# A change to a kernel

A Trainium2 kernel in raw Bass for eight cores. Each change is traced through the code before it is run; then its result is given, and at the end why.

## The inputs

From the reference program:

~~~python
kernel_name = 'mk_prb_d1_jaxref_2048_6486e7'
def setup_inputs(seed: int = 0):
    np.random.seed(seed)
    _w = jnp.asarray
    def _L0_attn_setup():
        import jax, jax.numpy as jnp
        import numpy as np
        D_MODEL = 2048
        NUM_HEADS = 16
        NUM_GROUPS = 4
        HEAD_DIM = D_MODEL // NUM_HEADS
        ROPE_THETA = 10000.0
        def apply_rope(x):
            B, S, H, Dh = x.shape
            inv_freq = 1.0 / ROPE_THETA ** (jnp.arange(0, Dh, 2, dtype=jnp.float32) / Dh)
            pos = jnp.arange(S, dtype=jnp.float32)
            ang = pos[:, None] * inv_freq[None, :]
            cos = jnp.cos(ang)[None, :, None, :]
            sin = jnp.sin(ang)[None, :, None, :]
            x1 = x[..., 0::2]
            x2 = x[..., 1::2]
            r1 = x1 * cos - x2 * sin
            r2 = x1 * sin + x2 * cos
            return jnp.stack([r1, r2], axis=-1).reshape(B, S, H, Dh)
        key = jax.random.key(seed)
        kx, kq, kk, kv, ko = jax.random.split(key, 5)
        B, S = (4, 4096)
        x = jax.random.normal(kx, (B, S, D_MODEL), dtype=jnp.float32)
        init = 0.02
        Wq = jax.random.normal(kq, (D_MODEL, D_MODEL), dtype=jnp.float32) * init
        Wk = jax.random.normal(kk, (D_MODEL, D_MODEL), dtype=jnp.float32) * init
        Wv = jax.random.normal(kv, (D_MODEL, D_MODEL), dtype=jnp.float32) * init
        Wo = jax.random.normal(ko, (D_MODEL, D_MODEL), dtype=jnp.float32) * init
        return {'x': x, 'Wq': Wq, 'Wk': Wk, 'Wv': Wv, 'Wo': Wo}
    _L0_attn_in = _L0_attn_setup()
    def _L0_ffn_setup():
        import jax, jax.numpy as jnp
        import numpy as np
        DIM = 2048
        HID = 5632
        ZERO_POINT = 128.0
        def _qlinear(x, wq, scale):
            W = (wq.astype(jnp.float32) - ZERO_POINT) * scale[:, None]
            return jnp.einsum('bsd,hd->bsh', x, W)
        key = jax.random.key(seed)
        ks = jax.random.split(key, 7)
        B, S = (4, 2048)
        sg = jax.random.uniform(ks[1], (HID,)) * (0.02 / np.sqrt(DIM)) + 0.0001
        su = jax.random.uniform(ks[3], (HID,)) * (0.02 / np.sqrt(DIM)) + 0.0001
        sd = jax.random.uniform(ks[5], (DIM,)) * (0.02 / np.sqrt(HID)) + 0.0001
        return {'x': jax.random.normal(ks[0], (B, S, DIM), dtype=jnp.float32), 'wq_gate': jax.random.randint(ks[2], (HID, DIM), 0, 256, dtype=jnp.int32), 's_gate': sg, 'wq_up': jax.random.randint(ks[4], (HID, DIM), 0, 256, dtype=jnp.int32), 's_up': su, 'wq_down': jax.random.randint(ks[6], (DIM, HID), 0, 256, dtype=jnp.int32), 's_down': sd}
    _L0_ffn_in = _L0_ffn_setup()
    _d = {
        "L0_attn_x": _L0_attn_in["x"],
        "L0_attn_Wq": _L0_attn_in["Wq"],
        "L0_attn_Wk": _L0_attn_in["Wk"],
        "L0_attn_Wv": _L0_attn_in["Wv"],
        "L0_attn_Wo": _L0_attn_in["Wo"],
        "L0_ffn_wq_gate": _L0_ffn_in["wq_gate"],
        "L0_ffn_s_gate": _L0_ffn_in["s_gate"],
        "L0_ffn_wq_up": _L0_ffn_in["wq_up"],
        "L0_ffn_s_up": _L0_ffn_in["s_up"],
        "L0_ffn_wq_down": _L0_ffn_in["wq_down"],
        "L0_ffn_s_down": _L0_ffn_in["s_down"],
    }
    _x0 = _d["L0_attn_x"]
    _d["L0_attn_x"] = jax.random.normal(jax.random.fold_in(jax.random.key(seed), 1), (2, 8192, 2048), dtype=_x0.dtype)
    del _x0
    return _d
~~~

## The kernel

This version passes the check below. Parts that the changes do not touch are left out, as marked.

~~~python
import numpy as np
import contextlib
import ml_dtypes
import concourse.bass as bass
import concourse.mybir as mybir
from concourse.bass_utils import run_bass_kernel_spmd
F32 = mybir.dt.float32
BF16 = mybir.dt.bfloat16
U8 = mybir.dt.uint8
AF = mybir.ActivationFunctionType
ALU = mybir.AluOpType
AX = mybir.AxisListType
# ... lines 13 to 17 left out
NCH = 2
NGRP = CH // 8
NBAT = NGRP // 4
# ... lines 21 to 24 left out
KB = 1024
# ... lines 26 to 28 left out
AHEAD = 4
X1A, X2B, DAB, S1, SA, SB, S2 = range(7)
D1, D7, D2, D5, D6 = range(5)
class Unit:
    def __init__(self, kind, c, u, i, nj):
        self.kind = kind
# ... lines 35 to 45 left out
        un = Unit(kind, c, len(units), n[kind], nj)
# ... lines 47 to 69 left out
def build_program():
# ... lines 71 to 75 left out
    dwo = nc.dram_tensor("wo", [8, 128, 4096], BF16, kind="ExternalInput").ap()
# ... lines 77 to 90 left out
    def at(name, shape, dt, o):
        k = names[name] = names.get(name, 0) + 1
        return nc.alloc_sbuf_tensor_at(f"{name}_{k}", shape, dt, offset=BASE + o)
    X7 = at("X7", [128, 7 * 4096], BF16, 0)
    Qb = at("Qb", [128, 16384], BF16, 56 * KB)
    Vb = at("Vb", [128, 16384], BF16, 88 * KB)
    Kb = at("Kb", [128, 16384], BF16, 120 * KB)
    xbuf = [at("xbuf", [128, 2048], F32, o * KB) for o in (56, 64, 72, 80, 120, 128, 136, 144)]
    xn_b = [at("xn_b", [128, 2048], BF16, (88 + 4 * k) * KB) for k in range(4)]
    TX = at("TX", [128, 8192], BF16, 104 * KB)
    xpre = at("xpre", [128, 2048], F32, 188 * KB)
    xpre_n = at("xpre_n", [128, 2048], BF16, 188 * KB)
    xn_l = [at("xn_l", [128, 2048], BF16, o * KB) for o in (24, 28, 32, 36, 140, 144, 148, 16)]
    attn = [at("attn", [128, 8192], BF16, (120 + 16 * k) * KB) for k in range(2)]
# ... lines 105 to 112 stand in the diff
        "fz": [at("raw", [128, 6144], BF16, o * KB) for o in (140, 167)],
    }
    DF = {
        "all": [at("wdf", [128, 5120], BF16, o * KB) for o in (160, 178)],
# ... lines 117 to 123 stand in the diff
           (at("sta", [128, 2048], F32, 188 * KB), 0, 1024, 512)]
    G = at("gate", [128, 2048], BF16, 188 * KB)
    ST = [at("st", [128, 2048], F32, o * KB) for o in (0, 8)]
# ... lines 127 to 133 stand in the diff
        t = at(name, shape, dt, m)
        m += nbytes
        return t
    eye_f = ata("eye_f", [128, 128], F32, 512)
    eye_b = ata("eye_b", [128, 128], BF16, 256)
# ... lines 139 to 151 left out
    ri4 = ata("ri4", [128, 12], F32, 48)
    assert BASE + m <= 229376 - 512, f"sbuf over budget: {BASE + m}"
    pq = nc.alloc_psum_tensor("pq", [128, 2048], F32)
    p3 = pq[:, 1536:2048]
    pb4 = nc.alloc_psum_tensor("pb4", [128, 1024], BF16)
    pb5 = nc.alloc_psum_tensor("pb5", [128, 1024], BF16)
    pb6 = nc.alloc_psum_tensor("pb6", [128, 1024], BF16)
    pb7 = nc.alloc_psum_tensor("pb7", [128, 1024], BF16)
# ... lines 160 to 171 stand in the diff
    s_eye = sem("s_eye")
    s_scl = sem("s_scl")
# ... lines 174 to 203 left out
    v_c = sem("v_c")
    a_qe = sem("a_qe")
# ... lines 206 to 211 left out
    p_tp = sem("p_tp")
    v_y = sem("v_y")
# ... lines 214 to 227 stand in the diff
    PER = len(UNITS) // NCH
    GU0 = 24
    WO0 = GU0 + 2 * AHEAD
    EF0 = WO0 + 8
    FA0 = EF0 + 2 * (GP[0] - AHEAD)
    FZ0 = PER - 8
    EIGHT = list(range(GU0, WO0)) + list(range(EF0, PER))
    TILES = (0, 4, 1, 5, 2, 6, 3, 7)
    BLOCKS = [(b % 2) * 16 + b // 2 for b in range(NBAT)]
    def stage(un):
        return un.kind if un.kind in ("fa", "fz") else "all"
    def raw_of(un):
        return RAW[stage(un)][un.u % 2]
    def df_of(un):
# ... lines 242 to 255 stand in the diff
        return t[:, o:o + 512]
    def parts(place):
        t, first, far, near = place
        return view(t, first, [[far, 2], [near, 2], [1, 512]])
    def loads(un):
        k = un.u - un.c * PER
        if un.ct < 0:
            return un.c * 16 + (k // 2 + 1 if k < GU0 else GU0 // 2 + (k - WO0) // 2 + 1)
        return un.c * len(EIGHT) // 2 + EIGHT.index(k) // 2 + 1
    def view(t, off, dims):
        row = t[:].ap[0][0]
        return bass.AP(t, off, [[row, 128]] + dims)
    def operand(un, name, j):
        if un.kind in ("qkv", "gate", "up"):
# ... lines 270 to 279 stand in the diff
            return 7 * j + name
        if j < AHEAD:
            return 4 * j + name if name < SA else 16 + 3 * j + name - SA
# ... lines 283 to 295 left out
    def diff(un, k, j):
        o = (k * un.nj + j) * 128
        return df_of(un)[:, o:o + 128]
    def qkv_dst(un, b, tb):
        ob = 2 * un.pr + b
        slot = PERM[ob] if un.mat == 0 else ob
        return DST[un.mat][:].rearrange("p (g s i) -> p g s i", s=NH, i=8)[:, tb * 64:(tb + 1) * 64, slot, :]
    def by8(ap):
        return ap.rearrange("p (g i) -> p g i", i=8)
    def issue_x(e, k, half):
        rows = TILES[k] * 128 + 64 * half
        e.dma_start(xbuf[k][64 * half:64 * half + 64, :], dx[rows:rows + 64, :]).then_inc(s_x[k], 16)
    def sync_program(e):
# ... lines 309 to 326 left out
        def store_ahead(i):
            e.wait_ge(a_pn, i + 1)
# ... lines 329 to 334 stand in the diff
                e.wait_ge(v_c, 6 * un.u + 6)
                e.dma_start(scr_parts(un), parts(STW[0])).then_inc(s_do[0], 16)
            else:
                e.wait_ge(a_we, 2 * un.i + 2)
                e.wait_ge(v_c, 6 * un.u + 6)
                e.dma_start(scr_parts(un), parts(STW[1])).then_inc(s_do[1], 16)
        def load_last(un):
# ... lines 342 to 347 left out
            else:
                e.wait_ge(p_prod, 7 * (un.c * PER + FZ0))
# ... lines 350 to 362 left out
        for c in range(NCH):
            base = c * PER
            if c == 0:
                for k in range(8):
                    issue_x(e, k, 0)
                load_raw(UNITS[base])
                load_raw(UNITS[base + 1])
                load_ahead(0)
            for k in range(2, GU0):
                load_raw(UNITS[base + k])
                if c == 0 and k % 2 == 1 and k < 18:
# ... lines 374 to 379 stand in the diff
                if k + 2 < 8:
                    load_raw(UNITS[base + WO0 + k + 2])
                store_partial(UNITS[base + WO0 + k])
            load_last(UNITS[base + FZ0])
            load_last(UNITS[base + FZ0 + 1])
# ... lines 385 to 405 left out
    def gpsimd_program(e):
# ... lines 407 to 412 left out
        def load_raw(un):
            u = un.u
            k = u - un.c * PER
            if k in (FA0, FA0 + 1):
                e.wait_ge(p_prod, 7 * (un.c * PER + EF0))
# ... lines 418 to 420 left out
            elif k == FZ0:
                e.wait_ge(p_prod, 7 * (un.c * PER + FA0 + 8))
# ... lines 423 to 428 left out
            elif un.kind == "up":
                src = dwu[GOFF[un.g] + un.j]
# ... lines 431 to 451 stand in the diff
            if un.g == 0 and un.op == 0:
                e.wait_ge(s_do[0], 16 * 4 * (un.c + 1))
                e.wait_ge(s_do[1], 16 * 4 * (un.c + 1))
            e.dma_start(scr_parts(un), parts(STA[k]), accum_op=ALU.add).then_inc(s_acc[k], 16)
        for c in range(NCH):
            base = c * PER
            load_raw(UNITS[base + EIGHT[0]])
# ... lines 459 to 473 stand in the diff
        def wait_b(w):
            if w.kind == "qkv":
                e.wait_ge(a_qe, 2 * w.i + 1)
            elif w.kind == "wo":
# ... lines 478 to 486 left out
        def wait_c(w):
            if w.kind == "qkv":
                e.wait_ge(a_qe, 2 * w.i + 2)
# ... lines 490 to 493 left out
            elif w.kind == "up":
                e.wait_ge(v_a, 4 * w.i + 2)
            elif w.kind == "fa":
                e.wait_ge(a_f, 4 * w.i + 2)
# ... lines 498 to 523 stand in the diff
                wait_b(w)
            if un.ct >= 0:
                e.wait_ge(a_ct, un.ct + 1)
# ... lines 527 to 532 stand in the diff
                e.wait_ge(v_xs, 5 * un.c + 2)
# ... lines 534 to 541 stand in the diff
                    e.wait_ge(v_y, 2 * w.i + 1)
            if k == 0:
# ... lines 544 to 551 stand in the diff
            if un.kind == "fz" and un.op > 0:
# ... lines 553 to 579 stand in the diff
                last = UNITS[c * PER + 15]
                e.wait_ge(a_qe, 2 * last.i + 2)
                e.wait_ge(v_c, 6 * last.u + 6)
# ... lines 583 to 586 left out
            for j in range(4):
                g = b * 4 + j
# ... lines 589 to 595 stand in the diff
                e.wait_ge(a_qe, 2 * last.i + 2)
# ... lines 597 to 626 stand in the diff
            e.wait_ge(v_f, 4 * un.i + 4)
            for h, bank, tiles in ((0, BAh[s], (2, 1)), (1, pb7[:], (0, 3))):
                if h == 1:
                    e.wait_ge(v_y, 2 * un.i)
                for j in range(4):
                    for b in range(2):
                        o = tiles[b] * 512 + j * 128
                        ins = e.transpose(bank[:, j * 256 + b * 128:j * 256 + (b + 1) * 128], ot[:, o:o + 128], eye_b[:])
                ins.then_inc(p_tp, 1)
        e.wait_ge(v_const, 4)
        for c in range(NCH):
            for i in range(8):
                n = 8 * c + i
                for h in range(2):
# ... lines 641 to 651 left out
                    elif c > 0:
                        e.wait_ge(v_y, 16 * c - 2)
                        if i == 1 and h == 1:
                            e.wait_ge(v_c, 6 * PER * c)
                    src = xn_b[n % 4] if c == 0 else xn_l[i]
                    for j in range(8):
                        kc = h * 8 + j
                        ins = e.transpose(pb[:, j * 128:(j + 1) * 128], src[:, kc * 128:(kc + 1) * 128], eye_b[:])
# ... lines 660 to 674 left out
    def vector_program(e):
        def diffs(un):
# ... lines 677 to 683 left out
            if k < 2:
                e.wait_ge(p_prod, 7 * PER * un.c)
# ... lines 686 to 691 left out
            e.tensor_tensor(view(df, 0, [[n, 3], [1, n]]), view(raw, 0, [[n, 3], [1, n]]),
                            view(raw, 3 * n, [[0, 3], [1, n]]), ALU.subtract).then_inc(v_df, 1)
            e.tensor_tensor(view(df, 3 * n, [[n, 2], [1, n]]), view(raw, n, [[n, 2], [1, n]]),
                            view(raw, 0, [[0, 2], [1, n]]), ALU.subtract).then_inc(v_df, 1)
        def unit(un):
# ... lines 697 to 717 stand in the diff
                e.wait_ge(s_scr[un.op % 2], 16 * (i // 2 + 1))
                ot, st = OT[un.op % 2], ST[un.op % 2]
# ... lines 720 to 723 left out
            e.tensor_tensor(s4[:], s4[:], BB[s], ALU.subtract).then_inc(v_c, 1)
            h0, h1 = 2 * (GOFF[un.g] + un.j), 2 * (GOFF[un.g] + un.j) + 1
            o0, o1 = 2 * un.op, 2 * un.op + 1
            if un.kind == "up":
                e.wait_ge(a_g, 4 * i + 4)
                if un.g == 0 and un.j < AHEAD:
                    e.wait_ge(p_av, NBAT * un.c + 6 * un.j + 4)
                if un.g == 0 and un.j == AHEAD:
                    e.wait_ge(s_do[1], 16 * 4 * (un.c + 1))
                e.scalar_tensor_tensor(act(un, SB, un.j), BB[s], suT[:, h0:h0 + 1], G[:, 0:512],
                                       ALU.mult, ALU.mult).then_inc(v_a, 1)
# ... lines 735 to 742 stand in the diff
                if un.g == 0 and un.j < AHEAD:
                    e.wait_ge(p_av, NBAT * un.c + 6 * un.j + 6)
                e.scalar_tensor_tensor(act(un, S2, un.j), BC[s], suT[:, h1:h1 + 1], G[:, 512:1024],
                                       ALU.mult, ALU.mult).then_inc(v_a, 1)
# ... lines 747 to 754 stand in the diff
            e.wait_ge(v_c, 6 * u + 3)
            if un.kind == "qkv":
                e.tensor_tensor(qkv_dst(un, 0, 0), by8(s4[:]), by8(BA[s]), ALU.add).then_inc(v_c, 1)
            elif un.kind == "wo":
                e.tensor_tensor(part(STW[un.op % 2], 2), s4[:], BA[s], ALU.add).then_inc(v_c, 1)
            else:
                e.tensor_tensor(s4[:], s4[:], BA[s], ALU.add).then_inc(v_c, 1)
            if un.kind == "up":
                e.wait_ge(v_c, 6 * u + 5)
                e.scalar_tensor_tensor(act(un, X1A, un.j), s4[:], suT[:, h0:h0 + 1], G[:, 1024:1536],
                                       ALU.mult, ALU.mult).then_inc(v_a, 1)
            if un.kind == "fz":
                e.wait_ge(v_c, 6 * u + 5)
                e.scalar_tensor_tensor(ot[:, 1024:1536], s4[:], sdT[:, o0:o0 + 1], st[:, 1024:1536],
# ... lines 769 to 784 stand in the diff
                                       ALU.mult, ALU.mult).then_inc(v_a, 1)
                e.wait_ge(v_a, 4 * i + 4)
                if un.g == 0 and un.j < AHEAD:
                    e.wait_ge(p_av, NBAT * un.c + 8 * un.j + 7)
                e.tensor_tensor(act_pair(un, S1, SA, un.j), act_pair(un, SB, S2, un.j),
                                act_twice(un, X1A, un.j), ALU.add).then_inc(v_as, 1)
                e.wait_ge(v_as, 3 * i + 1)
                e.tensor_tensor(act_pair(un, SB, S2, un.j), act_pair(un, SB, S2, un.j),
                                act_twice(un, X2B, un.j), ALU.add).then_inc(v_as, 1)
                e.tensor_tensor(act(un, DAB, un.j), act(un, X1A, un.j), act(un, X2B, un.j),
                                ALU.subtract).then_inc(v_as, 1)
            if un.kind == "fz":
# ... lines 797 to 817 stand in the diff
            e.wait_ge(p_tp, 2 * un.i + 1)
            e.tensor_tensor(XR[k][:, 0:1024], BAh[s], XR[k][:, 0:1024], ALU.add).then_inc(v_y, 1)
            e.wait_ge(p_tp, 2 * un.i + 2)
            e.tensor_tensor(XR[k][:, 1024:2048], pb7[:], XR[k][:, 1024:2048], ALU.add).then_inc(v_y, 1)
        def stats_ahead(i):
# ... lines 823 to 825 left out
            for j in range(4):
                ins = e.bn_stats(bn6[:, 24 * sl + 6 * j:24 * sl + 6 * j + 6], xpre[:, 512 * j:512 * (j + 1)])
            ins.then_inc(v_bn, 1)
# ... lines 829 to 832 left out
        def scale_ahead(i):
# ... lines 834 to 836 left out
            e.reciprocal(rstd[:, sl:sl + 1], stdt[:, sl:sl + 1]).then_inc(v_rc, 1)
            e.wait_ge(v_rc, n + 1)
            e.tensor_scalar(nmr[:, sl:sl + 1], mv2[:, 2 * sl:2 * sl + 1], rstd[:, sl:sl + 1], -1.0,
                            ALU.mult, ALU.mult).then_inc(v_nmr, 1)
# ... lines 841 to 843 left out
        for c in range(NCH):
            def stats(i):
# ... lines 846 to 850 left out
                for j in range(4):
                    ins = e.bn_stats(bn6[:, 24 * sl + 6 * j:24 * sl + 6 * j + 6], xbuf[n][:, 512 * j:512 * (j + 1)])
# ... lines 853 to 875 left out
            def x_sum(name):
                x1a, x2b = X7[:, X1A * 4096:(X1A + 1) * 4096], X7[:, X2B * 4096:(X2B + 1) * 4096]
                x1b, x2a = TX[:, 0:4096], TX[:, 4096:8192]
# ... lines 879 to 885 left out
                elif name == SA:
                    e.tensor_tensor(dst, x1a, x2a, ALU.add).then_inc(v_xs, 1)
                elif name == DAB:
                    if c > 0:
                        e.wait_ge(p_tp, 16 * c)
                    e.tensor_tensor(dst, x1a, x2b, ALU.subtract).then_inc(v_xs, 1)
                elif name == S2:
                    if c > 0:
                        e.wait_ge(s_y[1], 32 * 4 * c)
                    e.tensor_tensor(dst, x2a, x2b, ALU.add).then_inc(v_xs, 1)
                else:
                    e.tensor_tensor(dst, x1a, x1b, ALU.add).then_inc(v_xs, 1)
# ... lines 898 to 905 left out
            else:
                for i in range(8):
# ... lines 908 to 910 left out
                    if i == 5:
                        diffs(UNITS[c * PER])
            x_sum(SB)
            x_sum(SA)
            x_sum(DAB)
            x_sum(S2)
            x_sum(S1)
# ... lines 918 to 924 stand in the diff
            if c + 1 == NCH:
                add_rows(UNITS[(c + 1) * PER - 1])
    def scalar_program(e):
# ... lines 928 to 954 left out
                e.wait_ge(v_c, 6 * w.u + 6)
        def unit(un):
# ... lines 957 to 963 stand in the diff
                n = 8 + k // 2
# ... lines 965 to 967 left out
            e.wait_ge(p_prod, 7 * u + 1)
# ... lines 969 to 988 stand in the diff
                e.activation(xpre_n[:], xpre[:], AF.Identity, bias=nmr[:, sl:sl + 1],
                             scale=rstd[:, sl:sl + 1]).then_inc(a_pn, 1)
            if un.kind == "qkv":
                e.wait_ge(v_c, 6 * u + 3)
                e.activation(qkv_dst(un, 0, 1), by8(BB[s]), AF.Copy).then_inc(a_qe, 1)
# ... lines 994 to 996 left out
                e.activation(qkv_dst(un, 1, 0), by8(BC[s]), AF.Copy).then_inc(a_qe, 1)
# ... lines 998 to 1000 left out
            if un.kind == "wo":
                st = STW[un.op % 2]
                if un.op >= 2 or un.c > 0:
                    e.wait_ge(s_do[un.op % 2], 16 * (i // 2))
                e.wait_ge(v_c, 6 * u + 3)
# ... lines 1006 to 1018 stand in the diff
                    e.wait_ge(v_a, 4 * i)
                if un.g == 0 and un.j == AHEAD:
                    e.wait_ge(s_do[0], 16 * 4 * (un.c + 1))
                if un.g == 1 and un.j == 0:
# ... lines 1023 to 1040 stand in the diff
                o0, o1 = 2 * un.op, 2 * un.op + 1
                st = STA[un.op % 2]
# ... lines 1043 to 1045 left out
                e.activation(part(st, 0), BB[s], AF.Copy, scale=sdT[:, o0:o0 + 1]).then_inc(a_f, 1)
                e.wait_ge(v_c, 6 * u + 4)
                e.activation(part(st, 1), BC[s], AF.Copy, scale=sdT[:, o1:o1 + 1]).then_inc(a_f, 1)
# ... lines 1049 to 1051 left out
                e.activation(part(st, 2), s4[:], AF.Copy, scale=sdT[:, o0:o0 + 1]).then_inc(a_f, 1)
                e.wait_ge(v_c, 6 * u + 6)
                e.activation(part(st, 3), s1[:], AF.Copy, scale=sdT[:, o1:o1 + 1]).then_inc(a_f, 1)
        def exponentials(c, b):
# ... lines 1056 to 1074 stand in the diff
                    issue_x(e, i, 1)
                e.wait_ge(v_const, 3)
            def evict_xnt(i):
# ... lines 1078 to 1086 left out
                e.activation(dst, PBQ[(2 * i) % 4].rearrange("p (k t) -> p k t", t=128), AF.Copy).then_inc(a_xnt, 1)
            if c == 0:
                for i in range(8):
# ... lines 1090 to 1096 left out
                    for h in range(2):
                        e.activation(xn_b[sl][:, h * 1024:(h + 1) * 1024], xbuf[n][:, h * 1024:(h + 1) * 1024], AF.Identity,
                                     bias=nmr[:, sl:sl + 1], scale=rstd[:, sl:sl + 1]).then_inc(a_xn, 1)
# ... lines 1100 to 1135 left out
def kernel(L0_attn_x, L0_attn_Wq, L0_attn_Wk, L0_attn_Wv, L0_attn_Wo,
# ... lines 1137 to 1139 left out
    wq, wk, wv, wo, wg, wu, wd = _prep_weights(
# ... lines 1141 to 1167 left out
~~~

## The check

Each version is built for the chip and then run in the instruction-level simulator with its race detector on. The run must end, and the outputs must be finite and agree with the reference within bounds. A version can fail by a data race, a semaphore race, a deadlock, NaN or inf, wrong values, a read of memory that it has not written, or a refusal by the build. The simulator fills memory that was never written with NaN and refuses most reads of bytes that still belong to an earlier tile.

## Change 1, to the kernel above

~~~diff
--- before.py
+++ after.py
@@ -105,8 +105,7 @@
     asum = at("asum", [128, 16384], BF16, 88 * KB)
     ASUM = {S1: 0, SA: 1024, DAB: 8192}
     act7 = at("act7", [128, 96 * 512], BF16, 56 * KB)
-    VTS = at("vT_s", [128, 2 * 528], BF16, 192 * KB)
-    ON = [at("o_n", [128, 512], BF16, 192 * KB + 2112 + 1024 * k) for k in range(2)]
+    VTS = at("vT_s", [128, 4 * 576], BF16, 192 * KB)
     RAW = {
         "all": [at("raw", [128, 4096], BF16, o * KB) for o in (152, 170)],
         "fa": [at("raw", [128, 5120], BF16, o * KB) for o in (130, 140)],
@@ -117,7 +116,7 @@
         "fa": [at("wdf", [128, 6400], BF16, o * KB) for o in (152, 170)],
         "fz": [at("wdf", [128, 7680], BF16, o * KB) for o in (152, 179)],
     }
-    SNAP = [at("snap", [128, 512], F32, 196 * KB + 256 + 2048 * k) for k in range(3)]
+    SNAP = [at("snap", [128, 512], F32, 196 * KB + 512 + 2048 * k) for k in range(3)]
     STW = [(at("stw", [128, 2048], F32, 188 * KB), 0, 1024, 512),
            (at("stw", [128, 4096], F32, 104 * KB), 512, 2048, 1024)]
     STA = [(at("sta", [128, 8192], F32, 165 * KB), 0, 4608, 512),
@@ -127,7 +126,7 @@
     OT = [at("outT", [128, 2048], BF16, o * KB) for o in (16, 20)]
     XR = [at("xres", [128, 2048], F32, o * KB) for o in (40, 48)]
     scl_stage = at("scl_stage", [44, 384], F32, 197 * KB)
-    m = 202 * KB + 256
+    m = 202 * KB + 512
     def ata(name, shape, dt, nbytes):
         nonlocal m
         m = (m + 63) // 64 * 64
@@ -160,12 +159,10 @@
     BA = [pq[:, 0:512], pb4[:].bitcast(F32)]
     BB = [pq[:, 512:1024], pb5[:].bitcast(F32)]
     BC = [pq[:, 1024:1536], pb6[:].bitcast(F32)]
-    BF = [p3, p3]
     BAh = [pq[:, 0:512].bitcast(BF16), pb4[:]]
     PBQ = [pq[:, 512 * k:512 * (k + 1)].bitcast(BF16) for k in range(4)]
     pS = pb7[:].bitcast(F32)
-    pVT = pq[:, 1024:1536].bitcast(BF16)
-    pOT = pb7[:]
+    AVG = 256
     stx = contextlib.ExitStack()
     def sem(name):
         return stx.enter_context(nc.semaphore(name))
@@ -214,14 +211,12 @@
     p_sc = sem("p_sc")
     a_exp = sem("a_exp")
     v_one = sem("v_one")
-    p_vt = sem("p_vt")
-    a_vt = sem("a_vt")
+    s_vt = [sem(f"s_vt{k}") for k in range(4)]
+    s_ot = [sem(f"s_ot{k}") for k in range(2)]
     p_av = sem("p_av")
     v_ri = sem("v_ri")
-    v_on = sem("v_on")
-    p_ot = sem("p_ot")
-    a_at = sem("a_at")
-    g_at = sem("g_at")
+    a_on = sem("a_on")
+    v_at = sem("v_at")
     DST = [Qb, Kb, Vb]
     DW = [dwq, dwk, dwv]
     UNITS = schedule()
@@ -242,14 +237,26 @@
         return DF[stage(un)][un.u % 2]
     def banks(un):
         return 1 if GU0 <= un.u - un.c * PER < WO0 else un.u % 2
+    def bank_f(un):
+        return pb7[:].bitcast(F32) if GU0 <= un.u - un.c * PER < WO0 else p3
     def before(un):
         for v in range(un.u - 1, -1, -1):
             if banks(UNITS[v]) == banks(un):
                 return UNITS[v]
         return None
-    def slots(un):
+    POINTS = [(4, 5), range(7), (0, 2, 4), range(7), (0, 2, 4), range(7), (0, 2, 4)]
+    FIRST = [sum(len(p) for p in POINTS[:r]) for r in range(len(POINTS))]
+    def step(un, n):
         r = un.u - un.c * PER - GU0
-        return [5 * r + n for n in range(5)] if 0 <= r < 7 else []
+        if not 0 <= r < len(POINTS) or n not in POINTS[r]:
+            return None
+        return FIRST[r] + list(POINTS[r]).index(n)
+    def o_n(b):
+        if b + 4 < NBAT:
+            return attn[BLOCKS[b + 4] // 16][:, BLOCKS[b + 4] % 16 * 512:(BLOCKS[b + 4] % 16 + 1) * 512]
+        return VTS[:, b % 4 * 576:b % 4 * 576 + 512]
+    def came(c, n, k):
+        return 16 * (NBAT // 2 * c + (n + 1 - k) // 2)
     def part(place, n):
         t, first, far, near = place
         o = first + n // 2 * far + n % 2 * near
@@ -270,10 +277,10 @@
             return X7[:, (name * 8 + j) * 512:(name * 8 + j + 1) * 512]
         if un.kind == "wo":
             if name in (X1A, SB):
-                return attn[name == SB][:, j * 512:(j + 1) * 512]
+                return view(attn[name == SB], j * 8, [[128, 64], [1, 8]])
             if name in (X2B, S2):
-                return attn[name == X2B][:, (8 + j) * 512:(9 + j) * 512]
-            return view(asum, ASUM[name] + j * 128, [[2048, 4], [1, 128]])
+                return view(attn[name == X2B], (8 + j) * 8, [[128, 64], [1, 8]])
+            return view(asum, ASUM[name] + j * 8, [[2048, 4], [64, 16], [1, 8]])
         return act(un, name, j)
     def slot(un, name, j):
         if un.g > 0:
@@ -329,6 +336,24 @@
             e.dma_start(xns[i], xpre_n[:]).then_inc(s_pst, 16)
         def load_rows(i):
             e.dma_start(xn_l[i][:], xns[i]).then_inc(s_xl[i], 16)
+        def turn_v(c, b):
+            t = NBAT * c + b
+            if b == 0:
+                last = UNITS[c * PER + GU0 - 1]
+                e.wait_ge(a_qe, 2 * last.i + 2)
+                e.wait_ge(v_c, 6 * last.u + 6)
+                e.wait_ge(v_one, c + 1)
+            if b >= 4:
+                e.wait_ge(p_av, t - 3)
+            e.dma_start_transpose(view(VTS, b % 4 * 576, [[144, 4], [1, 128]]),
+                                  Vb[:, BLOCKS[b] * 512:(BLOCKS[b] + 1) * 512]).then_inc(s_vt[b % 4], 16)
+        def turn_back(c, b):
+            t = NBAT * c + b
+            e.wait_ge(a_on, t + 1)
+            if t >= 2:
+                e.wait_ge(s_ot[b % 2], 16 * (t // 2))
+            e.dma_start_transpose(view(attn[BLOCKS[b] // 16], BLOCKS[b] % 16 * 512, [[128, 4], [1, 128]]),
+                                  o_n(b)).then_inc(s_ot[b % 2], 16)
         def store_partial(un):
             if un.op % 2 == 0:
                 e.wait_ge(a_we, 2 * un.i + 2)
@@ -374,6 +399,12 @@
                     store_ahead((k - 3) // 2)
                 if c == 0 and k % 2 == 0 and 4 <= k < 18:
                     load_ahead((k - 2) // 2)
+            for b in range(4):
+                turn_v(c, b)
+            for b in range(NBAT):
+                turn_back(c, b)
+                if b + 4 < NBAT:
+                    turn_v(c, b + 4)
             load_raw(UNITS[base + WO0])
             load_raw(UNITS[base + WO0 + 1])
             for k in range(8):
@@ -431,21 +462,6 @@
             else:
                 src = dwd[un.op][:, GOFF[un.g] * 512:(GOFF[un.g] + un.nj) * 512]
             e.dma_start(raw_of(un)[:, 0:un.nj * 512], src).then_inc(s_r8[u % 2], 16)
-        def attn_sums(c, q):
-            t = slice(128 * q, 128 * q + 128)
-            a = attn[0][:].rearrange("p (h t) -> p h t", t=512)
-            b = attn[1][:].rearrange("p (h t) -> p h t", t=512)
-            x1a, x2a, x1b, x2b = a[:, 0:8, t], a[:, 8:16, t], b[:, 0:8, t], b[:, 8:16, t]
-            n = 20 * c + 5 * q
-            e.wait_ge(a_at, NBAT * c + 8 * (q + 1))
-            e.tensor_tensor(view(asum, ASUM[S1] + 2048 * q, [[128, 8], [1, 128]]), x1a, x1b, ALU.add).then_inc(g_at, 1)
-            e.wait_ge(g_at, n + 1)
-            e.tensor_tensor(x1b, x1b, x2b, ALU.add).then_inc(g_at, 1)
-            e.tensor_tensor(view(asum, ASUM[SA] + 2048 * q, [[128, 8], [1, 128]]), x1a, x2a, ALU.add).then_inc(g_at, 1)
-            e.tensor_tensor(view(asum, ASUM[DAB] + 2048 * q, [[128, 8], [1, 128]]), x1a, x2b,
-                            ALU.subtract).then_inc(g_at, 1)
-            e.wait_ge(g_at, n + 3)
-            e.tensor_tensor(x2a, x2a, x2b, ALU.add).then_inc(g_at, 1)
         def add_partial(un):
             k = un.op % 2
             e.wait_ge(a_f, 4 * un.i + 4)
@@ -459,15 +475,7 @@
             load_raw(UNITS[base + EIGHT[1]])
             for n, k in enumerate(EIGHT):
                 if n + 2 < len(EIGHT):
-                    if k == GU0 + 6:
-                        attn_sums(c, 3)
                     load_raw(UNITS[base + EIGHT[n + 2]])
-                if k == GU0 + 1:
-                    attn_sums(c, 0)
-                if k == GU0 + 3:
-                    attn_sums(c, 1)
-                if k == GU0 + 5:
-                    attn_sums(c, 2)
                 if UNITS[base + k].kind == "fa":
                     add_partial(UNITS[base + k])
     def tensor_program(e):
@@ -498,26 +506,24 @@
             else:
                 e.wait_ge(v_f, 4 * w.i + 2)
         def product(un, bank, weights, k, name, first, last):
+            if un.kind == "wo" and un.op == 0 and name not in (X1A, X2B):
+                e.wait_ge(v_at, 20 * un.c + 15 + {S1: 1, SB: 2, SA: 3, DAB: 4, S2: 5}[name])
             for j in range(un.nj):
                 if un.kind in ("fa", "fz") and un.op == 0 and j == un.nj - 1 and name in (SB, SA, DAB):
                     e.wait_ge(v_as, 3 * (22 * un.c + GOFF[un.g] + GP[un.g] - 1) + (2 if name != DAB else 3))
-                ins = e.matmul(bank[banks(un)], weights(un, k, j), operand(un, name, j),
+                ins = e.matmul(bank_f(un) if bank is None else bank[banks(un)], weights(un, k, j), operand(un, name, j),
                                start=(first and j == 0), stop=(j == un.nj - 1), skip_group_check=True)
             ins.then_inc(p_prod, 1)
         def unit(un):
             u, s = un.u, un.u % 2
             k = u - un.c * PER
             w = before(un)
-            steps = slots(un)
             if k == 0:
                 e.wait_ge(a_xnt, 8 * (un.c + 1))
                 e.wait_ge(v_xnt, 8 * (un.c + 1))
                 e.wait_ge(v_xs, 5 * un.c + 1)
             if k == WO0:
-                e.wait_ge(v_on, NBAT * (un.c + 1))
-                e.wait_ge(a_at, NBAT * (un.c + 1))
-                e.wait_ge(a_vt, NBAT * (un.c + 1))
-                e.wait_ge(g_at, 20 * (un.c + 1))
+                e.wait_ge(a_on, NBAT * (un.c + 1))
             if un.kind in ("fa", "fz") and un.op == 0:
                 e.wait_ge(v_as, 3 * (22 * un.c + GOFF[un.g] + GP[un.g] - 1))
             if w is not None:
@@ -527,6 +533,7 @@
             else:
                 e.wait_ge(s_raw[s], 16 * loads(un))
             product(un, BB, block, 0, SB, True, True)
+            attention(un, 0)
             if w is not None:
                 wait_c(w)
             if k == 0:
@@ -534,8 +541,7 @@
             product(un, BC, block, 3, SA, True, True)
             if un.kind == "qkv" and un.mat == 2:
                 scores(un.c, 4 * un.pr)
-            if steps:
-                attention(un.c, steps[0])
+            attention(un, 1)
             if w is not None:
                 e.wait_ge(v_c, 6 * w.u + 5)
                 if w.kind == "fz":
@@ -544,8 +550,7 @@
                 e.wait_ge(v_xs, 5 * un.c + 3)
             e.wait_ge(v_df, 2 * u + 1)
             product(un, BA, diff, D1, DAB, True, True)
-            if steps:
-                attention(un.c, steps[1])
+            attention(un, 2)
             e.wait_ge(a_sn, 3 * u + 1)
             e.wait_ge(v_df, 2 * u + 2)
             product(un, BB, diff, D5, X2B, False, True)
@@ -553,27 +558,25 @@
                 transposes(UNITS[u - 1])
             if un.kind == "qkv" and un.mat == 2:
                 scores(un.c, 4 * un.pr + 1)
-            if steps:
-                attention(un.c, steps[2])
+            attention(un, 3)
             e.wait_ge(a_sn, 3 * u + 2)
             product(un, BC, diff, D2, X1A, False, True)
             if un.kind == "qkv" and un.mat == 2:
                 scores(un.c, 4 * un.pr + 2)
-            if steps:
-                attention(un.c, steps[3])
+            attention(un, 4)
             e.wait_ge(a_sn, 3 * u + 3)
             if k == 0:
                 e.wait_ge(v_xs, 5 * un.c + 4)
             product(un, BA, diff, D7, S2, False, True)
             if un.kind == "qkv" and un.mat == 2:
                 scores(un.c, 4 * un.pr + 3)
-            if steps:
-                attention(un.c, steps[4])
+            attention(un, 5)
             if k == 0:
                 e.wait_ge(v_xs, 5 * un.c + 5)
             if u > 0:
                 e.wait_ge(v_c, 6 * u)
-            product(un, BF, diff, D6, S1, True, True)
+            product(un, None, diff, D6, S1, True, True)
+            attention(un, 6)
         def scores(c, b):
             t = NBAT * c + b
             if b == 0:
@@ -589,7 +592,10 @@
                 e.matmul(pS[:, j * 128:(j + 1) * 128], Kb[:, g * 128:(g + 1) * 128],
                          Qb[:, g * 128:(g + 1) * 128], start=(j == 0), stop=False)
             e.matmul(pS, mkA[:], mkB[:], start=False, stop=True).then_inc(p_sc, 1)
-        def attention(c, b):
+        def attention(un, n):
+            c, b = un.c, step(un, n)
+            if b is None:
+                return
             t = NBAT * c + b
             if b == 0:
                 last = UNITS[c * PER + GU0 - 1]
@@ -597,30 +603,15 @@
                 e.wait_ge(v_c, 6 * last.u + 6)
                 e.wait_ge(a_exp, NBAT * (c + 1))
                 e.wait_ge(v_one, c + 1)
-            if b < NBAT:
-                if b >= 1:
-                    e.wait_ge(a_vt, t)
-                for j in range(4):
-                    g = BLOCKS[b] * 4 + j
-                    ins = e.transpose(pVT[:, j * 128:(j + 1) * 128], Vb[:, g * 128:(g + 1) * 128], eye_b[:])
-                ins.then_inc(p_vt, 1)
-            if 1 <= b <= NBAT:
-                e.wait_ge(a_vt, t)
-                if b >= 2:
-                    e.wait_ge(v_on, t - 1)
-                v = (b - 1) % 2 * 528
-                for j in range(4):
-                    g = BLOCKS[b - 1] * 4 + j
-                    ins = e.matmul(pq[:, j * 256:j * 256 + 129], Qb[:, g * 128:(g + 1) * 128],
-                                   VTS[:, v + j * 132:v + j * 132 + 129], start=True, stop=True)
-                ins.then_inc(p_av, 1)
-            if 2 <= b <= NBAT + 1:
-                e.wait_ge(v_on, t - 1)
-                if b >= 3:
-                    e.wait_ge(a_at, t - 2)
-                for j in range(4):
-                    ins = e.transpose(pOT[:, j * 128:(j + 1) * 128], ON[b % 2][:, j * 128:(j + 1) * 128], eye_b[:])
-                ins.then_inc(p_ot, 1)
+            e.wait_ge(s_vt[b % 4], 16 * (t // 4 + 1))
+            if t >= 2:
+                e.wait_ge(a_on, t - 1)
+            for j in range(4):
+                g = BLOCKS[b] * 4 + j
+                o = (b % 2 * 4 + j) * AVG
+                ins = e.matmul(pq[:, o:o + 129], Qb[:, g * 128:(g + 1) * 128],
+                               VTS[:, b % 4 * 576 + j * 144:b % 4 * 576 + j * 144 + 129], start=True, stop=True)
+            ins.then_inc(p_av, 1)
         def transposes(un):
             s = un.u % 2
             ot = OT[un.op % 2]
@@ -697,21 +688,22 @@
             u, s, i = un.u, banks(un), un.i
             k = u - un.c * PER
             s3, s4, s1 = SNAP
-            steps = slots(un)
             late = k in (FA0 + 7, FA0 + 8, FZ0)
+            if u > 0:
+                inverse(UNITS[u - 1], 6)
             if k != PER - 1 and not late:
                 diffs(UNITS[u + 1])
+            inverse(un, 0)
             if un.c == 0 and k < 16 and k % 2 == 1:
                 scale_ahead(k // 2)
             e.wait_ge(a_sn, 3 * u + 2)
             e.tensor_tensor(s4[:], s3[:], s4[:], ALU.add).then_inc(v_c, 1)
-            if steps:
-                normalize(un.c, steps[0] - 1)
+            inverse(un, 1)
             e.wait_ge(a_sn, 3 * u + 3)
             e.wait_ge(v_c, 6 * u + 1)
             e.tensor_tensor(s1[:], s4[:], s1[:], ALU.add).then_inc(v_c, 1)
-            if steps:
-                normalize(un.c, steps[1] - 1)
+            inverse(un, 2)
+            attn_sum(un, 0)
             if late:
                 diffs(UNITS[u + 1])
             if un.kind == "fz":
@@ -735,8 +727,8 @@
             if un.kind == "fz":
                 e.scalar_tensor_tensor(ot[:, 0:512], BB[s], sdT[:, o0:o0 + 1], st[:, 0:512],
                                        ALU.mult, ALU.add).then_inc(v_f, 1)
-            if steps:
-                normalize(un.c, steps[2] - 1)
+            inverse(un, 3)
+            attn_sum(un, 1)
             e.wait_ge(p_prod, 7 * u + 5)
             e.tensor_tensor(s1[:], s1[:], BC[s], ALU.subtract).then_inc(v_c, 1)
             if un.kind == "up":
@@ -747,8 +739,8 @@
             if un.kind == "fz":
                 e.scalar_tensor_tensor(ot[:, 512:1024], BC[s], sdT[:, o1:o1 + 1], st[:, 512:1024],
                                        ALU.mult, ALU.add).then_inc(v_f, 1)
-            if steps:
-                normalize(un.c, steps[3] - 1)
+            inverse(un, 4)
+            attn_sum(un, 2)
             if un.kind == "wo" and (un.op >= 2 or un.c > 0):
                 e.wait_ge(s_do[un.op % 2], 16 * (i // 2))
             e.wait_ge(p_prod, 7 * u + 6)
@@ -769,16 +761,16 @@
                                        ALU.mult, ALU.add).then_inc(v_f, 1)
                 if un.op > 0:
                     add_rows(UNITS[u - 1])
-            if steps:
-                normalize(un.c, steps[4] - 1)
+            inverse(un, 5)
+            attn_sum(un, 3)
             e.wait_ge(p_prod, 7 * u + 7)
             e.wait_ge(v_c, 6 * u + 4)
             if un.kind == "qkv":
-                e.tensor_tensor(qkv_dst(un, 1, 1), by8(s1[:]), by8(BF[s]), ALU.add).then_inc(v_c, 1)
+                e.tensor_tensor(qkv_dst(un, 1, 1), by8(s1[:]), by8(bank_f(un)), ALU.add).then_inc(v_c, 1)
             elif un.kind == "wo":
-                e.tensor_tensor(part(STW[un.op % 2], 3), s1[:], BF[s], ALU.add).then_inc(v_c, 1)
-            else:
-                e.tensor_tensor(s1[:], s1[:], BF[s], ALU.add).then_inc(v_c, 1)
+                e.tensor_tensor(part(STW[un.op % 2], 3), s1[:], bank_f(un), ALU.add).then_inc(v_c, 1)
+            else:
+                e.tensor_tensor(s1[:], s1[:], bank_f(un), ALU.add).then_inc(v_c, 1)
             if un.kind == "up":
                 e.wait_ge(v_c, 6 * u + 6)
                 e.scalar_tensor_tensor(act(un, X2B, un.j), s1[:], suT[:, h1:h1 + 1], G[:, 1536:2048],
@@ -797,21 +789,41 @@
                 e.wait_ge(v_c, 6 * u + 6)
                 e.scalar_tensor_tensor(ot[:, 1536:2048], s1[:], sdT[:, o1:o1 + 1], st[:, 1536:2048],
                                        ALU.mult, ALU.add).then_inc(v_f, 1)
-        def normalize(c, b):
-            if not 0 <= b < NBAT:
+            attn_sum(un, 4)
+        def inverse(un, n):
+            b = step(un, n)
+            if b is None:
                 return
-            t = NBAT * c + b
-            r = ri4[:, b % 3 * 4:b % 3 * 4 + 4]
-            av = pq[:, 0:1024].rearrange("p (g d) -> p g d", d=256)
+            t = NBAT * un.c + b
+            av = view(pq, b % 2 * 4 * AVG + 128, [[AVG, 4], [1, 1]])
             e.wait_ge(p_av, t + 1)
             if t >= 3:
-                e.wait_ge(v_on, t - 2)
-            e.reciprocal(r.rearrange("p (g o) -> p g o", o=1), av[:, :, 128:129]).then_inc(v_ri, 1)
-            e.wait_ge(v_ri, t + 1)
-            if b >= 2:
-                e.wait_ge(p_ot, t - 1)
-            e.tensor_tensor(ON[b % 2][:].rearrange("p (g d) -> p g d", d=128), av[:, :, 0:128],
-                            view(ri4, b % 3 * 4, [[1, 4], [0, 128]]), ALU.mult).then_inc(v_on, 1)
+                e.wait_ge(a_on, t - 2)
+            e.reciprocal(view(ri4, b % 3 * 4, [[1, 4], [1, 1]]), av).then_inc(v_ri, 1)
+        def attn_sum(un, n):
+            k = un.u - un.c * PER - GU0
+            if k not in (2, 4, 6, 7):
+                return
+            c, q = un.c, (2, 4, 6, 7).index(k)
+            a, b = (view(attn[h], 2048 * q, [[128, 16], [1, 64]]) for h in range(2))
+            x1a, x1b = a, b
+            x2a, x2b = (view(attn[h], 2048 * q + 64, [[128, 16], [1, 64]]) for h in range(2))
+            def out(name):
+                return view(asum, ASUM[name] + 2048 * q, [[64, 16], [1, 64]])
+            if n == 0:
+                e.wait_ge(s_ot[0], came(c, 8 * (q + 1), 0))
+                e.wait_ge(s_ot[1], came(c, 8 * (q + 1), 1))
+                e.tensor_tensor(out(S1), x1a, x1b, ALU.add).then_inc(v_at, 1)
+            if n == 1:
+                e.wait_ge(v_at, 20 * c + 5 * q + 1)
+                e.tensor_tensor(x1b, x1b, x2b, ALU.add).then_inc(v_at, 1)
+            if n == 2:
+                e.tensor_tensor(out(SA), x1a, x2a, ALU.add).then_inc(v_at, 1)
+            if n == 3:
+                e.tensor_tensor(out(DAB), x1a, x2b, ALU.subtract).then_inc(v_at, 1)
+            if n == 4:
+                e.wait_ge(v_at, 20 * c + 5 * q + 3)
+                e.tensor_tensor(x2a, x2a, x2b, ALU.add).then_inc(v_at, 1)
         def add_rows(un):
             s, k = un.u % 2, un.op % 2
             e.wait_ge(s_res[k], 16 * (un.i // 2 + 1))
@@ -918,7 +930,7 @@
             for k in range(PER):
                 if k == GU0:
                     e.wait_ge(p_prod, 7 * (c * PER + GU0 - 8))
-                    e.memset(view(VTS, 128, [[132, 8], [1, 1]]), 1.0).then_inc(v_one, 1)
+                    e.memset(view(VTS, 128, [[144, 16], [1, 1]]), 1.0).then_inc(v_one, 1)
                 unit(UNITS[c * PER + k])
                 if c == 0 and k < 16 and k % 2 == 0:
                     stats_ahead(k // 2)
@@ -957,7 +969,6 @@
             u, s, i = un.u, banks(un), un.i
             k = u - un.c * PER
             s3, s4, s1 = SNAP
-            steps = slots(un)
             w = UNITS[u - 1] if u > 0 else None
             ahead = UNITS[u + 1] if k + 1 < PER and UNITS[u + 1].ct >= 0 else None
             if un.c == 0 and k < 16 and k % 2 == 1:
@@ -969,20 +980,21 @@
             if w is not None:
                 e.wait_ge(v_c, 6 * w.u + 1)
             e.activation(s3[:], BB[s], AF.Copy).then_inc(a_sn, 1)
+            if u > 0:
+                normalize(UNITS[u - 1], 6)
+            normalize(un, 0)
             e.wait_ge(p_prod, 7 * u + 2)
             if w is not None:
                 wait_s4(w)
             e.activation(s4[:], BC[s], AF.Copy).then_inc(a_sn, 1)
             if un.kind == "qkv" and un.mat == 2:
                 exponentials(un.c, 4 * un.pr)
-            if steps:
-                evict_step(un.c, steps[0])
+            normalize(un, 1)
             e.wait_ge(p_prod, 7 * u + 3)
             if w is not None:
                 wait_s1(w)
             e.activation(s1[:], BA[s], AF.Copy).then_inc(a_sn, 1)
-            if steps:
-                evict_step(un.c, steps[1])
+            normalize(un, 2)
             if un.c == 0 and k < 16 and k % 2 == 1:
                 sl = k // 2 % 4
                 e.wait_ge(v_nmr, 8 + k // 2 + 1)
@@ -1006,13 +1018,13 @@
                 e.activation(part(st, 0), BB[s], AF.Copy).then_inc(a_we, 1)
                 e.wait_ge(v_c, 6 * u + 4)
                 e.activation(part(st, 1), BC[s], AF.Copy).then_inc(a_we, 1)
-            if un.kind == "up" and steps:
-                evict_step(un.c, steps[2])
-                evict_step(un.c, steps[3])
+            if un.kind == "up":
+                normalize(un, 3)
+                normalize(un, 4)
             if ahead is not None and un.kind not in ("gate", "fa"):
                 center(ahead)
-            if un.kind == "up" and steps:
-                evict_step(un.c, steps[4])
+            if un.kind == "up":
+                normalize(un, 5)
             if un.kind == "gate":
                 h0, h1 = 2 * (GOFF[un.g] + un.j), 2 * (GOFF[un.g] + un.j) + 1
                 if i > 0:
@@ -1023,18 +1035,15 @@
                     e.wait_ge(s_acc[1], 16 * 4 * (un.c + 1))
                 e.wait_ge(v_c, 6 * u + 3)
                 e.activation(G[:, 0:512], BB[s], AF.Silu, scale=sgT[:, h0:h0 + 1]).then_inc(a_g, 1)
-                if steps:
-                    evict_step(un.c, steps[2])
+                normalize(un, 3)
                 e.wait_ge(v_c, 6 * u + 4)
                 e.activation(G[:, 512:1024], BC[s], AF.Silu, scale=sgT[:, h1:h1 + 1]).then_inc(a_g, 1)
-                if steps:
-                    evict_step(un.c, steps[3])
+                normalize(un, 4)
                 if ahead is not None:
                     center(ahead)
                 e.wait_ge(v_c, 6 * u + 5)
                 e.activation(G[:, 1024:1536], s4[:], AF.Silu, scale=sgT[:, h0:h0 + 1]).then_inc(a_g, 1)
-                if steps:
-                    evict_step(un.c, steps[4])
+                normalize(un, 5)
                 e.wait_ge(v_c, 6 * u + 6)
                 e.activation(G[:, 1536:2048], s1[:], AF.Silu, scale=sgT[:, h1:h1 + 1]).then_inc(a_g, 1)
             if un.kind == "fa":
@@ -1056,19 +1065,20 @@
             t = NBAT * c + b
             e.wait_ge(p_sc, t + 1)
             e.activation(Qb[:, b * 512:(b + 1) * 512], pS, AF.Exp, bias=shift_t[:], scale=RSQ).then_inc(a_exp, 1)
-        def evict_step(c, b):
-            t = NBAT * c + b
-            if b < NBAT:
-                e.wait_ge(p_vt, t + 1)
-                if b >= 2:
-                    e.wait_ge(p_av, t - 1)
-                e.activation(view(VTS, b % 2 * 528, [[132, 4], [1, 128]]),
-                             pVT[:, 0:512].rearrange("p (g d) -> p g d", d=128), AF.Copy).then_inc(a_vt, 1)
-            if 2 <= b <= NBAT + 1:
-                e.wait_ge(p_ot, t - 1)
-                half, at32 = BLOCKS[b - 2] // 16, BLOCKS[b - 2] % 16 * 4
-                e.activation(attn[half][:].rearrange("p (h gg i) -> p h gg i", gg=64, i=8)[:, :, at32:at32 + 4, :],
-                             pOT[:, 0:512].rearrange("p (g h i) -> p h g i", g=4, i=8), AF.Copy).then_inc(a_at, 1)
+        def normalize(un, n):
+            b = step(un, n)
+            if b is None:
+                return
+            t = NBAT * un.c + b
+            on = o_n(b)
+            e.wait_ge(v_ri, t + 1)
+            if b == NBAT - 4:
+                e.wait_ge(p_av, t + 1)
+            for j in range(4):
+                o = (b % 2 * 4 + j) * AVG
+                r = b % 3 * 4 + j
+                ins = e.activation(on[:, j * 128:(j + 1) * 128], pq[:, o:o + 128], AF.Copy, scale=ri4[:, r:r + 1])
+            ins.then_inc(a_on, 1)
         for c in range(NCH):
             if c == 0:
                 for i in range(8):
~~~

### Trace

1. Hunks in order.
 - Buffers: `VTS` becomes four slots of 576 columns, `ON` goes, `SNAP` and the tail constants move up 256 bytes.
 - PSUM: `BF`, `pVT` and `pOT` go; `AVG = 256` spreads the AV results over all four banks of `pq`.
 - Semaphores: six go; `s_vt[4]`, `s_ot[2]`, `a_on`, `v_at` come.
 - Helpers: `bank_f`, `POINTS`, `step`, `o_n`, `came`. The "wo" operands are re-indexed.
 - SP: `turn_v` and `turn_back` DMA transposes. GpSimd: `attn_sums` removed.
 - PE: AV products only, at up to seven points of a unit. DVE: `inverse` and `attn_sum`. Memset of 16 ones columns. ACT: `normalize` replaces `evict_step`.

2. Space. `VTS` is 4*576*2 = 4608 bytes, 192 KB to 196 KB + 512. `SNAP` is 3*2048 from there to 202 KB + 512, where `m` now starts. These abut exactly. The assert on `BASE + m` sees 256 bytes more; `BASE` and several constants are left out, so that total cannot be formed. Semaphores rise by two net.

3. Schedule of points. The lengths 2, 7, 3, 7, 3, 7, 3 sum to 32 = NBAT. r=0 holds b 0,1; r=1 holds 2..8; r=2 9..11; r=3 12..18; r=4 19..21; r=5 22..28; r=6 29..31. ACT calls points 3 to 5 in both the "gate" and the "up" branch, and point 6 comes in the next unit on DVE and ACT. Every b is met on all three engines.

4. Legality of the transposes. They are 2-byte, issued from SP, with destination in SBUF and 128 partitions. The Trainium skill's DMA page asks for 32-byte alignment: 144*2 = 288 = 9*32 and 576*2 = 1152 = 36*32, and `attn` steps are 256 bytes. The same page warns of silent corruption between two transposing streams; all of these come from SP, one stream, and no printed line issues a transpose elsewhere. A `[128,512]` source against a `[128][4][128]` destination fits block-wise transposition; the skill does not give the builder's shape rule, so some risk stays.

5. Layout. `Vb` per group is (head, token) in columns, so the turned block has those on partitions and d in columns, as the AV product needs. Turned back, group gg of a half sits at gg*128 + h*8 + i. Operand `view(attn, j*8, [[128,64],[1,8]])` reads head j over 64 groups: 512 columns. `asum` is written `[[64,16],[1,64]]` at 2048q and read `[[2048,4],[64,16],[1,8]]` from j*8: q, group, token. These agree.

6. VTS slot reuse. `turn_v(b)` waits `p_av` t-3, which is attention(b-4) finished, same slot. PE waits `s_vt[b%4]` at 16*(t//4+1): t=0 gives 16, t=4 gives 32, t=32 gives 144, the ninth transfer of that slot. Only one transfer per semaphore is in flight. Does memset race with the transposes? `turn_v` at b=0 waits `v_one`, and the destination skips column 128 of each 144.

7. `o_n`. For b<28 it is the attn block of b+4. ACT writes it over `Kb`; ACT itself waited on all `p_sc` for the exponentials, so scores are finished. `turn_back(b+4)` overwrites it; its wait `s_ot[b%2]` at 16*(t//2) covers every earlier same-parity turn-back, including b. b=4: 32 means turn-backs 0 and 2 landed. For b=28..31 it is VTS slot b%4, last read by attention(b); `v_ri` and `p_av` order that. It destroys ones columns, but the memset is repeated each chunk, after `attn_sum` has waited for all turn-backs.

8. PSUM. b even uses `pq` banks 0,1, b odd banks 2,3. PE waits `a_on` t-1, that is b-2 normalized, and that followed `v_ri`. ACT reads b while PE writes b+1: different banks. `S1` products in these units go to `pb7`. Was `pS` still being read there? In unit 24, attention b=0 at point 4 waits `a_exp` 32 before the S1 product. Later S1 products wait `v_c` 6u. `p3` is free since b=0 waits `v_c` of unit 23. WO0 waits `a_on` for all 32 before touching `pq`.

9. `ri4` over the chunk edge. c=1, b=0 uses slot 0, last used by c=0, b=30; `inverse` waits only `a_on` 30, one short. However it first waits `p_av` 33, and PE attention t=32 waited `a_on` 31, which covers b=30. For b=1, PE waited 32. Closed.

10. `act` writes over `Qb`. SB of j is block 17+3j, b = 6j+3, wait 6j+4. X1A is block 4j, b = 8j, with the last wait 6j+6: j=3 gives 24 against 25 needed. That unit is r=7, and DVE's own inverse of b=31 waited `p_av` 32 already. At r=1, waits of 4, 6, 7 meet PE issuing b=4 before X2B, b=5 before X1A, b=6 before S2: no cycle.

11. `attn_sum` over `Vb`. Quarter q writes blocks 4q..4q+3 and 16+4q, 16+4q+1, whose b are at most 8q+6. It waits for 8(q+1) turn-backs: `came(c,8,0)` = `came(c,8,1)` = 16*(16c+4). Those imply the matching `turn_v` reads ended. In-place writes wait `v_at` +1 and +3 after the readers of x1b and x2a. PE waits 15 plus 1..5 by name in the right order, and X2B and X1A follow later waits.

12. Deadlock check. `attn_sum` at k=2 needs turn_back(7), hence `a_on` 8, normalized in r=1 at point 5. At k=4, 16 needs b=15 in r=3; at k=6, b=23 in r=5; at k=7, b=31 in r=6. SP issues turn_v(b+4) after turn_back(b), needing only p_av b+1. PE point 0 of r=2 (b=9) needs b=7; point 2 (b=10) needs b=8, which ACT normalizes after the s3 copy of the same unit. DVE diffs of WO0 in unit 31 wait on a SP load behind turn_back(31), whose inverse was in unit 30.

13. Is there a cycle through `center(ahead)`? ACT now waits `v_ri` of point 0, which DVE gives after `diffs(u+1)`. The waits in `diffs` are left out. In the passing code ACT centers u+1 only after the `v_df` values that `diffs(u+1)` itself gives, so `diffs` cannot wait for that centering there either. No new cycle.

14. `STW[0]` parts 2 and 3 cover 192 to 196 KB, over the VTS slots that turn-backs read. DVE writes them in WO0, after its own `s_ot` waits in unit 31. ACT writes parts 0 and 1, 188 to 192 KB, outside VTS. `STW[1]` uses the f32 ranges 512..1023 and so on, between DAB pieces.

15. No race, cycle or missing write appears. The riskiest access is turn_back(b+4) over the staging of b, closed by `e.wait_ge(s_ot[b % 2], 16 * (t // 2))`. What remains is the builder's shape rule for the transpose and the unseen space total. The forecast is a pass.

Verdict before the run: it passes the check (chance of passing: 79 in 100).

### Result

The version passed the check. It also gave the right result on a Trainium2 chip.

## Why change 1 passed

A near version failed with a data race:

~~~text
PsumBankConflict: PSUM bank conflict (core 0): DVE READ(pq) and the earlier PE WRITE(pq) both use PSUM bank 1, partitions 0-31, and nothing orders them: the earlier instruction is PE instruction #1689 and engine DVE is only synchronized with PE instructions through #1679.
Prior Instruction I-3292 :  PE Matmult out=[dt.float32@pq_set+860:[[2048, 128], [1, 129]]] in=[dt.bfloat16@vT_s_1_74_set+720:[[2304, 128], [1, 129]], dt.bfloat16@Qb_1_44_set+8320:[[16384, 128], [1, 128]]] start_tensor_calc=True stop_tensor_calc=True tile_size=(128, 128) tile_position=(0, 0) 
[cut]
~~~

From that version to this one:

~~~diff
--- before.py
+++ after.py
@@ -160,9 +160,8 @@
     BB = [pq[:, 512:1024], pb5[:].bitcast(F32)]
     BC = [pq[:, 1024:1536], pb6[:].bitcast(F32)]
-    BF = [p3, p3]
     BAh = [pq[:, 0:512].bitcast(BF16), pb4[:]]
     PBQ = [pq[:, 512 * k:512 * (k + 1)].bitcast(BF16) for k in range(4)]
     pS = pb7[:].bitcast(F32)
-    AVG = 172
+    AVG = 256
     stx = contextlib.ExitStack()
     def sem(name):
@@ -239,4 +238,6 @@
     def banks(un):
         return 1 if GU0 <= un.u - un.c * PER < WO0 else un.u % 2
+    def bank_f(un):
+        return pb7[:].bitcast(F32) if GU0 <= un.u - un.c * PER < WO0 else p3
     def before(un):
         for v in range(un.u - 1, -1, -1):
@@ -511,5 +512,5 @@
                 if un.kind in ("fa", "fz") and un.op == 0 and j == un.nj - 1 and name in (SB, SA, DAB):
                     e.wait_ge(v_as, 3 * (22 * un.c + GOFF[un.g] + GP[un.g] - 1) + (2 if name != DAB else 3))
-                ins = e.matmul(bank[banks(un)], weights(un, k, j), operand(un, name, j),
+                ins = e.matmul(bank_f(un) if bank is None else bank[banks(un)], weights(un, k, j), operand(un, name, j),
                                start=(first and j == 0), stop=(j == un.nj - 1), skip_group_check=True)
             ins.then_inc(p_prod, 1)
@@ -575,5 +576,5 @@
             if u > 0:
                 e.wait_ge(v_c, 6 * u)
-            product(un, BF, diff, D6, S1, True, True)
+            product(un, None, diff, D6, S1, True, True)
             attention(un, 6)
         def scores(c, b):
@@ -766,9 +767,9 @@
             e.wait_ge(v_c, 6 * u + 4)
             if un.kind == "qkv":
-                e.tensor_tensor(qkv_dst(un, 1, 1), by8(s1[:]), by8(BF[s]), ALU.add).then_inc(v_c, 1)
+                e.tensor_tensor(qkv_dst(un, 1, 1), by8(s1[:]), by8(bank_f(un)), ALU.add).then_inc(v_c, 1)
             elif un.kind == "wo":
-                e.tensor_tensor(part(STW[un.op % 2], 3), s1[:], BF[s], ALU.add).then_inc(v_c, 1)
-            else:
-                e.tensor_tensor(s1[:], s1[:], BF[s], ALU.add).then_inc(v_c, 1)
+                e.tensor_tensor(part(STW[un.op % 2], 3), s1[:], bank_f(un), ALU.add).then_inc(v_c, 1)
+            else:
+                e.tensor_tensor(s1[:], s1[:], bank_f(un), ALU.add).then_inc(v_c, 1)
             if un.kind == "up":
                 e.wait_ge(v_c, 6 * u + 6)
~~~

The tight place is the AV result in `pq` while the neighbouring block is still being written. With `AVG = 256`, `o = (b % 2 * 4 + j) * AVG` gives an even block offsets 0 to 768, banks 0 and 1, and an odd block 1024 to 1792, banks 2 and 3. DVE's `reciprocal` and ACT's `normalize` then read banks that PE's next product does not touch, and `e.wait_ge(a_on, t - 1)` holds PE before it returns to the same pair.

The near version had `AVG = 172`. Its message names a PE write at `pq_set+860`, which is 5*172: b odd, j=1, columns 860 to 988, so bank 1. An even block's j=3 starts at 516, its sum column at 644, also bank 1. In these units `banks` selects `pb4` to `pb6`, so the `reciprocal` is DVE's only read of bank 1 of `pq`. The pair is therefore `inverse` of an even block, synchronized by `e.wait_ge(p_av, t + 1)` only with that block's products, against the next odd block's matmul, which waits only for the block two back. The rule, from the message and the Trainium skill's PSUM page, is that two engines on one bank and quadrant collide even at different columns.

A stride of 256 also fills bank 3, columns 1536 to 2047, which is `p3`. Hence `bank_f` sends the S1 product of those units to `pb7`.

The trace in hindsight. Step 8 decided it: blocks of opposite parity on disjoint bank pairs, S1 moved to `pb7`, and the waits on `a_on`.

Step 11's bound holds: block 16+4q+1 has b = 8q+3 and block 4q+3 has b = 8q+6, so "at most 8q+6" is right for the blocks it lists. 

The result settles step 4's transpose shape doubt and step 2's unseen total. Step 13 rested on the left-out waits of `diffs` and an inference from the passing code.

To carry over. When the stride of PSUM results changes and blocks alternate between engines, compute the bank of every sub-result for both parities, and check what else lives in any bank newly filled.
